# A change to a kernel

A Trainium2 kernel in Tile. Each change is traced through the code before it is run; then its result is given, and at the end why.

## The inputs

From the reference program:

~~~python
kernel_name = 'mk_adj_preln_d2_adj_512_5e125e'
~~~

The reference program's inputs, by name, type and shape:

~~~text
x: float32 [128, 128, 512]
adj: float32 [128, 128, 128]
L0_gnn_W1: float32 [1024, 512]
L0_gnn_b1: float32 [1024]
L0_gnn_gamma: float32 [1024]
L0_gnn_beta: float32 [1024]
L0_gnn_W2: float32 [512, 1024]
L0_gnn_b2: float32 [512]
L1_gnn_W: float32 [512, 1024]
~~~

## The kernel

This version passes the check below.

~~~python
from contextlib import ExitStack
import concourse.bass as bass
import concourse.tile as tile
from concourse import mybir
from concourse._compat import with_exitstack
FP = mybir.dt.float32
FR = mybir.dt.float32r
AF = mybir.ActivationFunctionType
ALU = mybir.AluOpType
AX = mybir.AxisListType
PSUM = bass.MemoryType.PSUM
DRAM = bass.MemoryType.DRAM
EPS_LN = 1e-5
EPS_DEG = 1e-6
TINY = 1.1754943508222875e-38
DOWN = 1.0 - 2.0**-13
ONE_UP = 1.0 + 2.0**-12
@with_exitstack
def gnn_kernel(
    ctx: ExitStack,
    tc: tile.TileContext,
    x: bass.AP,
    adj: bass.AP,
    w1t: bass.AP,
    b1: bass.AP,
    gamma: bass.AP,
    beta: bass.AP,
    w2t: bass.AP,
    b2: bass.AP,
    wt: bass.AP,
    out: bass.AP,
):
    nc = tc.nc
    N, C, D = x.shape
    DH = w1t.shape[1]
    P = 128
    B = 32
    Q = P // B
    KD, KH = D // P, DH // P
    assert C == P and D == 512 and DH == 2 * D
    ADD, SUB, MUL, MAX, AND = ALU.add, ALU.subtract, ALU.mult, ALU.max, ALU.bitwise_and
    copy = nc.scalar.activation
    HALVES = slice(0, 512), slice(512, 1024)
    const = ctx.enter_context(tc.tile_pool(name="const", bufs=1))
    left = ctx.enter_context(tc.tile_pool(name="left", bufs=1))
    pool = ctx.enter_context(tc.tile_pool(name="pool", bufs=1))
    dram = ctx.enter_context(tc.tile_pool(name="dram", bufs=3, space=DRAM))
    psum = ctx.enter_context(tc.tile_pool(name="psum", bufs=6, space=PSUM))
    def bank(name):
        return psum.tile([P, 512], FP, tag="w", name=name)
    def small_bank(name):
        return psum.tile([P, 512], FP, tag="n", name=name, bufs=2)
    b1_bc = const.tile([P, DH], FP, name="b1_bc")
    b2_bc = const.tile([P, D], FP, name="b2_bc")
    c0 = const.tile([P, D], FP, name="c0")
    gb = const.tile([P, 2, KH], FP, name="gb")
    eps = const.tile([P, 1], FP, name="eps")
    eps_root = const.tile([P, 1], FP, name="eps_root")
    nc.vector.memset(eps, EPS_LN)
    class Half:
        def __init__(self, name):
            self.name = name
            self.raw = const.tile([P, KD, 512], FP, tag=name + "d", name=name + "r")
            self.h, self.l = (const.tile([P, KD, 512], FP, tag=name + m, name=name + m).bitcast(FR)
                              for m in "hl")
            self.d = None
        def up(self, i, eng=nc.scalar):
            t = self.raw[:, 2 * i : 2 * i + 2]
            if eng is nc.scalar:
                copy(t, t, AF.Copy, scale=4096.0)
            else:
                eng.tensor_scalar(t, t, 4096.0, None, MUL)
        def high(self, i):
            c = slice(2 * i, 2 * i + 2)
            copy(self.h[:, c], self.raw[:, c], AF.Copy, scale=DOWN / 4096.0)
        def low(self, i):
            c = slice(2 * i, 2 * i + 2)
            nc.vector.scalar_tensor_tensor(self.l[:, c], self.h[:, c], -4096.0, self.raw[:, c], MUL, ADD)
        def rest(self, i, eng=nc.vector):
            if self.d is None:
                self.d = const.tile([P, KD, 512], FP, tag=self.name + "d", name=self.name + "d").bitcast(FR)
            c = slice(2 * i, 2 * i + 2)
            eng.tensor_tensor(self.d[:, c], self.l[:, c], self.h[:, c], SUB)
    w1, w2, w3 = ([Half(f"w{n}{i}") for i in range(2)] for n in (1, 2, 3))
    def load_w1(half, i):
        src = w1t.rearrange("(k p) h -> p k h", p=P)
        c = slice(2 * i, 2 * i + 2)
        nc.sync.dma_start(out=w1[half].raw[:, c], in_=src[:, c, HALVES[half]])
    def load_w2(half):
        src = w2t.rearrange("(j k a) o -> j a k o", j=Q, a=B)
        for j in range(Q):
            nc.sync.dma_start(out=w2[half].raw[B * j : B * (j + 1)],
                              in_=src[j, :, KD * half : KD * (half + 1)])
    def load_w3(half):
        src = wt.rearrange("(n j k a) o -> n j a k o", n=2, j=Q, a=B)
        for j in range(Q):
            nc.sync.dma_start(out=w3[half].raw[B * j : B * (j + 1)], in_=src[1 - half, j])
    def scale_w2(k, eng):
        t = w2[k // KD].raw[:, k % KD]
        if eng is nc.scalar:
            copy(t, t, AF.Copy, scale=vector_of(1, k))
        else:
            eng.tensor_scalar(t, t, vector_of(1, k), None, MUL)
    def load_bias(dst, src):
        nc.sync.dma_start(out=dst, in_=src.partition_broadcast(P))
    def load_affine():
        for j in range(Q):
            for i, v in enumerate((beta, gamma)):
                nc.gpsimd.dma_start(
                    out=gb[B * j : B * (j + 1), i].rearrange("a (l m) -> a l m", m=2),
                    in_=v.rearrange("(l a) (j m) -> j a l m", a=B, j=Q)[j])
        nc.gpsimd.tensor_scalar(gb[:, 1], gb[:, 1], 4096.0, None, MUL)
    def vector_of(i, k):
        c = 2 * (k % 4) + k // 4
        return gb[:, i, c : c + 1]
    BETA = []
    def beta_row(k):
        if not BETA:
            BETA.append(bank("pc"))
        nc.tensor.matmul(BETA[0], vector_of(0, k).to_broadcast([P, P]), w2[k // KD].raw[:, k % KD],
                         start=(k == 0), stop=(k == KH - 1))
    def beta_out():
        nc.vector.tensor_copy(c0, BETA[0])
    X, ADJ, ADJB, ANT = {}, {}, {}, {}
    def load_blocks(dst, src, queue=nc.sync):
        for j in range(Q):
            queue.dma_start(
                out=dst[B * j : B * (j + 1)].rearrange("b (i a) -> b i a", a=B),
                in_=src.rearrange("(i b) (j a) -> j b i a", b=B, a=B)[j],
            )
    def load_x(g):
        X[g] = pool.tile([P, D], FP, tag="x", name="x_t", bufs=6)
        nc.sync.dma_start(out=X[g], in_=x[g])
    def load_adj(g):
        ADJ[g] = pool.tile([P, P], FP, tag="adj", name="adj_t")
        nc.sync.dma_start(out=ADJ[g], in_=adj[g])
    def load_adjb(g, queue=nc.sync):
        ADJB[g] = pool.tile([P, P], FP, tag="adjb", name="adjb", bufs=2)
        load_blocks(ADJB[g], adj[g], queue)
    STATS = {}
    def sums(key, src, junk, width, func=AF.Identity):
        STATS[key] = t = pool.tile([P, 8], FP, tag=f"st{key[0]}", name="st", bufs=2)
        copy(junk, src, func, accum_out=t[:, 0:1])
        copy(t[:, 1:2], t[:, 0:1], AF.Copy, scale=-1.0 / width)
    def spread(key, src, junk, width):
        t = STATS[key]
        copy(junk, src, AF.Square, bias=t[:, 1:2], accum_out=t[:, 2:3])
        copy(t[:, 3:4], t[:, 2:3], AF.Sqrt, bias=eps, scale=1.0 / width)
    def scales(g, kind):
        t = STATS[kind, g]
        nc.vector.reciprocal(t[:, 4:5], t[:, 3:4])
        nc.vector.tensor_tensor(t[:, 5:6], t[:, 1:2], t[:, 4:5], MUL)
    def normalise(key, dst, src, func):
        t = STATS.pop(key)
        copy(dst, src, func, bias=t[:, 5:6], scale=t[:, 4:5])
    SB, HT, S, DN, H0, Z, PZ, SPLIT = ({} for _ in range(8))
    def mean_operator(g):
        a = ADJ.pop(g)
        deg = pool.tile([P, 1], FP, tag="deg", name="deg", bufs=2)
        nc.vector.tensor_reduce(deg, a, AX.X, ADD)
        nc.vector.tensor_scalar(deg, deg, EPS_DEG, 1.0 / 4096.0, MAX, MUL)
        nc.vector.reciprocal(deg, deg)
        nc.vector.tensor_scalar(a, a, deg, None, MUL)
        ADJ[g] = a
    def mean_out(g):
        ANT[g] = trip_out(ADJ.pop(g), "an")
    def mean_in(g):
        d = ANT[g]
        ANT[g] = pool.tile([P, P], FP, tag="anb", name="anb")
        load_blocks(ANT[g], d)
    def mean_transpose(g):
        anb = ANT[g]
        full = pool.tile([P, P], FP, tag="ant", name="ant")
        nc.vector.transpose(full, anb)
        parts = pool.tile([P, 3, P], FP, tag="anp", name="anp").bitcast(FR)
        ANT[g] = h, l, d = [parts[:, i] for i in range(3)]
        copy(h, full, AF.Copy, scale=DOWN / 4096.0)
        def rest():
            nc.vector.scalar_tensor_tensor(l, h, -4096.0, full, MUL, ADD)
            nc.vector.scalar_tensor_tensor(d, h, -4097.0, full, MUL, ADD)
        SPLIT["an", g] = rest
    def mean_rest(g):
        SPLIT.pop(("an", g))()
    def incidence(g):
        HT[g] = at = pool.tile([P, P], FP, tag="ht", name="adjt")
        nc.vector.transpose(at, ADJB.pop(g))
        SB[g] = sb = pool.tile([P, P + 1], FP, tag="sb", name="sb")
        nc.vector.tensor_copy(sb[:, P : P + 1], at[:, 0:1])
        nc.vector.tensor_scalar(at, at, 0.0, None, ALU.not_equal)
        cnt = pool.tile([P, 1], FP, tag="cnt", name="cnt", bufs=2)
        nc.vector.tensor_reduce(cnt, at, AX.X, ADD)
        nc.vector.tensor_scalar(cnt, cnt, 1.0, None, MAX)
        nc.vector.reciprocal(cnt, cnt)
        nc.vector.tensor_scalar(sb[:, :P], at, cnt, None, MUL)
    def node_matrix(g):
        ps = small_bank("ps_s")
        nc.tensor.matmul(ps[:, : P + 1], HT.pop(g), SB.pop(g), start=True, stop=True)
        s = pool.tile([P, P + 1], FP, tag="s", name="s", bufs=4)
        copy(s, ps[:, : P + 1], AF.Copy)
        S[g] = s[:, :P]
        inv = pool.tile([P, 1], FP, tag="inv", name="inv", bufs=2)
        w = s[:, P : P + 1]
        nc.vector.tensor_scalar(inv, w, TINY, None, MAX)
        nc.vector.reciprocal(inv, inv)
        DN[g] = dn = pool.tile([P, 2], FP, tag="dinv", name="dinv", bufs=6)
        nc.vector.scalar_tensor_tensor(dn[:, 0:1], w, 0.0, inv, ALU.is_gt, MUL)
        nc.vector.tensor_scalar(dn[:, 1:2], dn[:, 0:1], ONE_UP, None, MUL)
    def x_sums(g, tag="B"):
        H0[g] = pool.tile([P, D], FP, tag=tag, name="h0")
        sums((1, g), X[g], H0[g], D)
        spread((1, g), X[g], H0[g], D)
    def x_norm(g):
        normalise((1, g), H0[g], X[g], AF.Relu)
    def residual(g, eng=nc.gpsimd):
        eng.tensor_tensor(X[g], X[g], H0[g], ADD)
        eng.tensor_tensor(X[g], X[g], b2_bc, ADD)
    def conv1_nodes(g):
        PZ[g] = z = small_bank("pz")
        for k in range(KD):
            nc.tensor.matmul(z[:, k * P : (k + 1) * P], H0[g][:, k * P : (k + 1) * P], S[g],
                             start=True, stop=True)
    def conv1_high(g, early=False):
        if early:
            z = [left.tile([P, KD, P], FP, tag=f"h{i}", name="z") for i in (1, 2, 3)]
        else:
            z = left.tile([P, 3, KD, P], FP, tag="z", name="z")
            z = [z[:, i] for i in range(3)]
        z = [v.bitcast(FR) for v in z]
        h, l, d = (v.rearrange("p k c -> p (k c)") for v in z)
        pz = PZ.pop(g)
        copy(h, pz, AF.Copy, scale=DOWN)
        Z[g] = [lambda k, v=v: v[:, k, :] for v in z]
        def low():
            nc.vector.tensor_tensor(l, pz, h, SUB)
        def rest():
            nc.vector.scalar_tensor_tensor(d, h, 2.0**-12, l, MUL, SUB)
        PZ[g] = low, rest
    def conv1_low(g):
        PZ[g][0]()
    def conv1_rest(g):
        PZ.pop(g)[1]()
    def product(left, halves, main, name):
        kk = KD * len(halves)
        def right(m, k):
            return getattr(halves[k // KD], "hld"[m])[:, k % KD, :]
        pm, pd = bank(name + "m"), bank(name + "d")
        for i in range(2):
            for k in range(kk):
                nc.tensor.matmul(pm, left[i](k), right(i, k), start=(i == 0 and k == 0),
                                 stop=(i == 1 and k == kk - 1))
        main(pm)
        for k in range(kk):
            nc.tensor.matmul(pd, left[2](k), right(2, k), start=(k == 0),
                             stop=(k == kk - 1), skip_group_check=True)
        return pd
    R, PR, NT, N_LEFT, G, PG, PY, H3, H3T, H_LEFT, GB, PB, OP = ({} for _ in range(13))
    def conv1_weights(g, half):
        PR[g, half] = product(Z[g], w1[half : half + 1], lambda pm: PY.update({(g, half): pm}), "r")
    def conv1_main(g, half):
        if half == 0:
            R[g] = pool.tile([P, DH], FP, tag="r", name="r")
        copy(R[g][:, HALVES[half]], PY.pop((g, half)), AF.Copy, scale=DN[g][:, 1:2])
    def conv1_out(g, half, eng=nc.gpsimd):
        cols = HALVES[half]
        r, dn = R[g][:, cols], DN[g]
        nc.vector.scalar_tensor_tensor(r, PR.pop((g, half)), dn[:, 0:1], r, MUL, ADD)
        eng.tensor_tensor(r, r, b1_bc[:, cols], ADD)
    def inner_sums(g):
        sums((2, g), R[g], R[g], DH, AF.Relu)
        spread((2, g), R[g], pool.tile([P, DH], mybir.dt.bfloat16, tag="junk", name="junk"), DH)
    def inner_norm(g):
        normalise((2, g), R[g], R[g], AF.Identity)
    def trip_out(src, name):
        d = dram.tile(list(src.shape), FP, tag=name + "d", name=name + "_scratch")
        nc.sync.dma_start(out=d, in_=src)
        return d
    def trip_in(d, tag, name):
        width = d.shape[1]
        t = (left if tag == "t2" else pool).tile([P, Q, width // P, B], FP, tag=tag, name=name + "b")
        for j in range(Q):
            nc.sync.dma_start(out=t[B * j : B * (j + 1)].rearrange("b i k a -> b i (k a)"),
                              in_=d.rearrange("(i b) (j e) -> j b i e", b=B, j=Q)[j])
        return t
    def turned(t, tag, name):
        nt = left.tile([P, t.shape[2], P], FP, tag=tag, name=name + "t")
        nc.vector.transpose(nt.rearrange("p k (i b) -> p k i b", b=B),
                            t.rearrange("p i k a -> p k i a"))
        return nt
    def inner_out(g):
        NT[g] = trip_out(R.pop(g), "n")
    def inner_in(g):
        NT[g] = trip_in(NT[g], "t2", "n")
    def split_high(key, a, tags):
        h, l, d = ([list(a.shape), FP, tag, key[0] + m] for tag, m in zip(tags, "hld"))
        def part(shape, dtype, tag, name):
            return left.tile(shape, dtype, tag=tag, name=name).bitcast(FR)
        h = part(*h)
        copy(h, a, AF.Copy, scale=DOWN)
        def low(eng=nc.gpsimd):
            SPLIT[key] = part(*l)
            eng.tensor_tensor(SPLIT[key], a, h, SUB)
        def rest():
            low = SPLIT.pop(key)
            t = part(*d)
            nc.vector.scalar_tensor_tensor(t, h, 2.0**-12, low, MUL, SUB)
            return [lambda k, v=v: v[:, k] for v in (h, low, t)] if len(a.shape) > 2 else (h, low, t)
        return low, rest
    def inner_turn(g):
        NT[g] = turned(NT[g], "t1", "n")
    def inner_high(g):
        NT[g] = split_high(("n", g), NT[g], ("t3", "t2", "t1"))
    def inner_low(g, *eng):
        NT[g][0](*eng)
    def inner_rest(g):
        N_LEFT[g] = NT.pop(g)[1]()
    def conv2_weights(g):
        PG[g] = product(N_LEFT.pop(g), w2, lambda pm: PY.update({g: pm}), "g")
    def conv2_main(g):
        G[g] = t = pool.tile([P, D], FP, tag="A", name="g")
        copy(t, PY.pop(g), AF.Copy, scale=ONE_UP)
    def conv2_weights_out(g):
        nc.vector.tensor_tensor(G[g], PG.pop(g), G[g], ADD)
    def conv2_bias(g, eng=nc.gpsimd):
        eng.tensor_tensor(G[g], G[g], c0, ADD)
    def conv2_nodes(g):
        PY[g] = py = small_bank("py")
        nc.tensor.matmul(py, S.pop(g), G.pop(g), start=True, stop=True)
    def conv2_out(g):
        nc.vector.scalar_tensor_tensor(X[g], PY.pop(g), DN.pop(g)[:, 0:1], X[g], MUL, ADD)
    def layer1_sums(g):
        H3[g] = pool.tile([P, D], FP, tag="A", name="h3")
        sums((3, g), X[g], H3[g], D)
    def layer1_spread(g):
        spread((3, g), X[g], H3[g], D)
    def layer1_norm(g):
        normalise((3, g), H3[g], X[g], AF.Relu)
    def layer1_trip_out(g):
        H3T[g] = trip_out(H3.pop(g), "h")
    def layer1_trip_in(g):
        H3T[g] = trip_in(H3T[g], "hbt", "h")
    def layer1_turn(g):
        H3T[g] = turned(H3T[g], "h1", "h")
    def layer1_high(g):
        H3T[g] = split_high(("h", g), H3T[g], ("h2", "h3", "h1"))
    def layer1_low(g):
        H3T[g][0](nc.vector)
    def layer1_rest(g):
        H_LEFT[g] = H3T.pop(g)[1]()
    def layer1_mean(g):
        GB[g] = t = pool.tile([P, D], FP, tag="B", name="gb_t")
        PB[g] = product(H_LEFT[g], w3[:1],
                        lambda pm: copy(t, pm, AF.Copy, scale=ONE_UP), "b")
    def layer1_mean_out(g):
        nc.vector.tensor_tensor(GB[g], PB.pop(g), GB[g], ADD)
    def layer1_mean_high(g):
        GB[g] = split_high(("b", g), GB[g], ("h2", "h3", "h1"))
    def layer1_mean_low(g):
        GB[g][0]()
    def layer1_mean_rest(g):
        GB[g] = GB[g][1]()
    def layer1_self(g):
        OP[g] = product(H_LEFT.pop(g), w3[1:], lambda pm: PB.update({g: pm}), "a")
    def layer1_self_main(g):
        o = pool.tile([P, D], FP, tag="hbt", name="o")
        copy(o, PB.pop(g), AF.Copy, scale=ONE_UP)
        OP[g] = o, OP[g]
    def aggregate(g):
        for i, (left, right) in enumerate(zip(ANT.pop(g), GB.pop(g))):
            nc.tensor.matmul(OP[g] if i == 2 else PB[g], left, right, start=False, stop=i > 0,
                             skip_group_check=True)
    def finish(g):
        o, pd = OP.pop(g)
        nc.vector.tensor_tensor(o, pd, o, ADD)
        nc.vector.scalar_tensor_tensor(X[g], o, 0.0, X[g], MAX, ADD)
        nc.sync.dma_start(out=out[g], in_=X.pop(g))
    def step(s, extra={}, done=()):
        def do(f, g, *a):
            if 0 <= g < N and f not in done:
                f(g, *a)
            for x in extra.get(f.__name__ + "".join(map(str, a)), ()):
                x()
        do(layer1_turn, s - 3)
        do(scales, s + 1, 1)
        do(layer1_self_main, s - 4)
        do(layer1_high, s - 3)
        do(x_norm, s + 1)
        do(conv2_bias, s - 2)
        do(layer1_low, s - 3)
        do(layer1_rest, s - 3)
        do(finish, s - 4)
        do(load_x, s + 2)
        do(conv1_weights, s, 0)
        do(conv1_main, s, 0)
        do(conv1_out, s, 0)
        do(residual, s + 1)
        do(mean_operator, s - 2)
        do(mean_out, s - 2)
        do(conv1_weights, s, 1)
        do(conv1_main, s, 1)
        do(conv1_out, s, 1)
        do(node_matrix, s + 1)
        do(conv2_nodes, s - 2)
        do(conv2_out, s - 2)
        do(conv1_nodes, s + 1)
        do(inner_turn, s - 1)
        do(layer1_sums, s - 2)
        do(inner_high, s - 1)
        do(inner_low, s - 1)
        do(layer1_spread, s - 2)
        do(scales, s - 2, 3)
        do(conv1_high, s + 1)
        do(layer1_mean, s - 3)
        do(layer1_norm, s - 2)
        do(layer1_trip_out, s - 2)
        do(conv1_low, s + 1)
        do(layer1_mean_out, s - 3)
        do(layer1_mean_high, s - 3)
        do(layer1_mean_low, s - 3)
        do(conv1_rest, s + 1)
        do(mean_transpose, s - 3)
        do(layer1_self, s - 3)
        do(inner_sums, s)
        do(inner_rest, s - 1)
        do(layer1_trip_in, s - 2)
        do(mean_rest, s - 3)
        do(mean_in, s - 2)
        do(layer1_mean_rest, s - 3)
        do(scales, s, 2)
        do(incidence, s + 2)
        do(inner_norm, s)
        do(inner_out, s)
        do(conv2_weights, s - 1)
        do(aggregate, s - 3)
        do(load_adjb, s + 4)
        do(load_adj, s - 1)
        do(inner_in, s)
        do(conv2_main, s - 1)
        do(x_sums, s + 2)
        do(conv2_weights_out, s - 1)
    def head():
        copy(eps_root, eps, AF.Sqrt)
        load_x(0)
        load_adjb(0, nc.scalar)
        for half in range(2):
            for i in range(2):
                load_w1(half, i)
        load_affine()
        load_x(1)
        load_adjb(1)
        load_bias(b1_bc, b1)
        for half in range(2):
            load_w2(half)
        load_bias(b2_bc, b2)
        load_x(2)
        load_adjb(2)
        load_adj(0)
        x_sums(0)
        w1[0].up(0)
        w1[0].high(0)
        scales(0, 1)
        x_norm(0)
        w1[0].up(1)
        w1[0].high(1)
        incidence(0)
        w1[0].low(0)
        node_matrix(0)
        conv1_nodes(0)
        w1[0].low(1)
        w1[1].up(0)
        w1[1].high(0)
        w1[0].rest(0)
        conv1_high(0)
        conv1_low(0)
        conv1_rest(0)
        w1[0].rest(1)
        w1[1].up(1)
        w1[1].high(1)
        w1[1].low(0)
        x_sums(1, "A")
        scales(1, 1)
        w1[1].low(1)
        incidence(1)
        x_norm(1)
        conv1_weights(0, 0)
        conv1_main(0, 0)
        for k in range(2):
            beta_row(k)
            scale_w2(k, nc.scalar)
        w1[1].rest(0)
        w1[1].rest(1)
        node_matrix(1)
        conv1_nodes(1)
        conv1_weights(0, 1)
        conv1_high(1, True)
        conv1_low(1)
        conv1_rest(1)
        conv1_main(0, 1)
        for k in range(2, 4):
            beta_row(k)
        conv1_weights(1, 0)
        conv1_out(0, 0, nc.vector)
        for k in range(2, 4):
            scale_w2(k, nc.vector)
        for i in range(2):
            w2[0].high(i)
        conv1_out(0, 1, nc.vector)
        load_adjb(3)
        load_w3(0)
        load_w3(1)
        for k in range(4, 8):
            beta_row(k)
        conv1_weights(1, 1)
        inner_sums(0)
        w2[0].low(0)
        w2[0].low(1)
        residual(0)
        for k in range(4, 6):
            scale_w2(k, nc.vector)
        scales(0, 2)
        inner_norm(0)
        inner_out(0)
        for k in range(6, 8):
            scale_w2(k, nc.vector)
        incidence(2)
        x_sums(2)
        scales(2, 1)
        w2[1].high(0)
        w2[1].low(0)
        x_norm(2)
        node_matrix(2)
        conv1_nodes(2)
        w2[1].high(1)
        w2[1].low(1)
        conv1_high(2)
        conv1_low(2)
        conv1_rest(2)
        conv1_main(1, 0)
        conv1_main(1, 1)
        beta_out()
        inner_in(0)
        load_x(3)
        load_adjb(4)
        load_x(4)
        load_adjb(5)
        inner_turn(0)
        inner_high(0)
        w3[0].up(0)
        w3[0].high(0)
        conv1_out(1, 0, nc.vector)
        inner_low(0, nc.vector)
        conv1_out(1, 1, nc.vector)
        conv1_weights(2, 0)
        conv1_weights(2, 1)
        for i in range(2):
            w2[0].rest(i)
        residual(1)
        inner_sums(1)
        w2[1].rest(0)
        scales(1, 2)
        inner_norm(1)
        inner_out(1)
        w3[0].up(1)
        w3[0].high(1)
        w2[1].rest(1)
        inner_rest(0)
        conv2_weights(0)
        residual(2)
        incidence(3)
        x_sums(3)
        scales(3, 1)
        x_norm(3)
        node_matrix(3)
        conv1_nodes(3)
        conv2_main(0)
        conv2_weights_out(0)
        conv2_bias(0, nc.vector)
        conv2_nodes(0)
        conv1_high(3, True)
        conv1_main(2, 0)
        conv1_main(2, 1)
        conv1_low(3)
        conv1_rest(3)
        conv1_weights(3, 0)
        conv1_weights(3, 1)
        inner_in(1)
        conv2_out(0)
        conv1_out(2, 0, nc.vector)
        layer1_sums(0)
        layer1_spread(0)
        inner_turn(1)
        conv1_out(2, 1, nc.vector)
        inner_high(1)
        scales(0, 3)
        inner_low(1, nc.vector)
        layer1_norm(0)
        layer1_trip_out(0)
        w3[0].low(0)
        w3[1].up(0)
        w3[1].high(0)
        inner_rest(1)
        conv2_weights(1)
        inner_sums(2)
        w3[0].low(1)
        scales(2, 2)
        conv2_main(1)
        inner_norm(2)
        conv2_weights_out(1)
        conv2_bias(1, nc.vector)
        conv2_nodes(1)
        conv2_out(1)
        inner_out(2)
        layer1_trip_in(0)
        mean_operator(0)
        mean_out(0)
        load_adj(1)
        w3[1].low(0)
        w3[1].up(1)
        w3[1].high(1)
        w3[1].low(1)
        residual(3)
        incidence(4)
        layer1_turn(0)
        layer1_high(0)
        layer1_low(0)
        layer1_rest(0)
        w3[0].rest(0)
        w3[0].rest(1)
        inner_in(2)
        mean_in(0)
        w3[1].rest(0)
        w3[1].rest(1)
        load_adjb(6)
        x_sums(4)
    with tc.manual_schedule():
        head()
        step(3, done=(conv1_weights, conv2_bias, conv2_nodes, conv2_out,
                      layer1_turn, layer1_high, layer1_low, layer1_rest))
        for s in range(4, N + 4):
            step(s)
_OUT = ((128, 128, 512), "float32")
def kernel(x, adj, L0_gnn_W1, L0_gnn_b1, L0_gnn_gamma, L0_gnn_beta, L0_gnn_W2, L0_gnn_b2, L1_gnn_W):
    import numpy as np
    import concourse.bacc as bacc
    from concourse.bass_utils import run_bass_kernel_spmd
    given = {
        "x": np.asarray(x),
        "adj": np.asarray(adj),
        "w1t": np.asarray(L0_gnn_W1).T,
        "b1": np.asarray(L0_gnn_b1),
        "gamma": np.asarray(L0_gnn_gamma).reshape(-1, 128).T,
        "beta": np.asarray(L0_gnn_beta).reshape(-1, 128).T,
        "w2t": np.asarray(L0_gnn_W2).T,
        "b2": np.asarray(L0_gnn_b2),
        "wt": np.asarray(L1_gnn_W).T,
    }
    nc = bacc.Bacc("TRN2", target_bir_lowering=False, num_devices=1)
    arrays, args = {}, []
    for name, a in given.items():
        a = np.ascontiguousarray(a)
        arrays[f"in_{name}_dram"] = a
        args.append(nc.dram_tensor(f"in_{name}_dram", a.shape, mybir.dt.from_np(a.dtype), kind="ExternalInput").ap())
    shape, dtype = _OUT
    args.append(nc.dram_tensor("out_dram", shape, mybir.dt.from_np(np.dtype(dtype)), kind="ExternalOutput").ap())
    with tile.TileContext(nc) as tc:
        gnn_kernel(tc, *args)
    r = run_bass_kernel_spmd(nc, [arrays], core_ids=[0])
    return r.results[0]["out_dram"]
~~~

## The check

Each version is built for the chip and then run in the instruction-level simulator with its race detector on. The run must end, and the outputs must be finite and agree with the reference within bounds. A version can fail by a data race, a semaphore race, a deadlock, NaN or inf, wrong values, a read of memory that it has not written, or a refusal by the build. The simulator fills memory that was never written with NaN and refuses most reads of bytes that still belong to an earlier tile. Tile gives a tile its slot at its first write; tiles of one tag take their slots in the order in which the code first writes them, while other ready work may be reordered; a deadlock over slots is found when the kernel is built. The race detector takes semaphore waits and drains, with what follows from them, as order. Queue order serves between TensorE's matmuls and transposes, except in the row-tile case below; on another engine it does not order a compute instruction's write after an earlier compute instruction's read, whatever the distance. It also counts as data races, when nothing orders them, two engines on one PSUM bank and 32-partition quadrant, reads included; two matmuls from different row tiles of one tiling mode into one bank and quadrant; and two Pool instructions in which different Q7 cores both read or both write the same 16 partitions, the cores being counted from each operand's start partition. A wait on an engine's compute instruction covers its earlier compute instructions. Most reads of SBUF or PSUM bytes last written under another tensor's name are refused, padding included.

## Change 1, to the kernel above

~~~diff
--- before.py
+++ after.py
@@ -198,8 +198,10 @@
         s = pool.tile([P, P + 1], FP, tag="s", name="s", bufs=4)
         copy(s, ps[:, : P + 1], AF.Copy)
         S[g] = s[:, :P]
+        DN[g] = s[:, P : P + 1]
+    def node_scale(g):
         inv = pool.tile([P, 1], FP, tag="inv", name="inv", bufs=2)
-        w = s[:, P : P + 1]
+        w = DN[g]
         nc.vector.tensor_scalar(inv, w, TINY, None, MAX)
         nc.vector.reciprocal(inv, inv)
         DN[g] = dn = pool.tile([P, 2], FP, tag="dinv", name="dinv", bufs=6)
@@ -347,7 +349,7 @@
     def layer1_rest(g):
         H_LEFT[g] = H3T.pop(g)[1]()
     def layer1_mean(g):
-        GB[g] = t = pool.tile([P, D], FP, tag="B", name="gb_t")
+        GB[g] = t = pool.tile([P, D], FP, tag="junk", name="gb_t")
         PB[g] = product(H_LEFT[g], w3[:1],
                         lambda pm: copy(t, pm, AF.Copy, scale=ONE_UP), "b")
     def layer1_mean_out(g):
@@ -371,71 +373,72 @@
     def finish(g):
         o, pd = OP.pop(g)
         nc.vector.tensor_tensor(o, pd, o, ADD)
-        nc.vector.scalar_tensor_tensor(X[g], o, 0.0, X[g], MAX, ADD)
-        nc.sync.dma_start(out=out[g], in_=X.pop(g))
+        nc.vector.scalar_tensor_tensor(o, o, 0.0, X.pop(g), MAX, ADD)
+        nc.sync.dma_start(out=out[g], in_=o)
     def step(s, extra={}, done=()):
         def do(f, g, *a):
             if 0 <= g < N and f not in done:
                 f(g, *a)
             for x in extra.get(f.__name__ + "".join(map(str, a)), ()):
                 x()
+        do(mean_in, s - 3)
+        do(load_adj, s - 2)
         do(layer1_turn, s - 3)
-        do(scales, s + 1, 1)
         do(layer1_self_main, s - 4)
         do(layer1_high, s - 3)
-        do(x_norm, s + 1)
         do(conv2_bias, s - 2)
         do(layer1_low, s - 3)
         do(layer1_rest, s - 3)
         do(finish, s - 4)
-        do(load_x, s + 2)
+        do(load_x, s + 3)
         do(conv1_weights, s, 0)
         do(conv1_main, s, 0)
         do(conv1_out, s, 0)
-        do(residual, s + 1)
-        do(mean_operator, s - 2)
-        do(mean_out, s - 2)
         do(conv1_weights, s, 1)
         do(conv1_main, s, 1)
+        do(node_matrix, s + 1)
         do(conv1_out, s, 1)
-        do(node_matrix, s + 1)
         do(conv2_nodes, s - 2)
         do(conv2_out, s - 2)
         do(conv1_nodes, s + 1)
+        do(conv1_high, s + 1)
         do(inner_turn, s - 1)
         do(layer1_sums, s - 2)
         do(inner_high, s - 1)
         do(inner_low, s - 1)
         do(layer1_spread, s - 2)
         do(scales, s - 2, 3)
-        do(conv1_high, s + 1)
-        do(layer1_mean, s - 3)
+        do(conv1_low, s + 1)
+        do(node_scale, s + 1)
+        do(conv1_rest, s + 1)
+        do(x_sums, s + 2)
         do(layer1_norm, s - 2)
         do(layer1_trip_out, s - 2)
-        do(conv1_low, s + 1)
+        do(scales, s + 2, 1)
+        do(layer1_mean, s - 3)
         do(layer1_mean_out, s - 3)
         do(layer1_mean_high, s - 3)
         do(layer1_mean_low, s - 3)
-        do(conv1_rest, s + 1)
+        do(residual, s + 2)
+        do(x_norm, s + 2)
         do(mean_transpose, s - 3)
         do(layer1_self, s - 3)
         do(inner_sums, s)
         do(inner_rest, s - 1)
         do(layer1_trip_in, s - 2)
         do(mean_rest, s - 3)
-        do(mean_in, s - 2)
         do(layer1_mean_rest, s - 3)
         do(scales, s, 2)
         do(incidence, s + 2)
+        do(mean_operator, s - 2)
+        do(mean_out, s - 2)
         do(inner_norm, s)
         do(inner_out, s)
         do(conv2_weights, s - 1)
         do(aggregate, s - 3)
         do(load_adjb, s + 4)
-        do(load_adj, s - 1)
         do(inner_in, s)
         do(conv2_main, s - 1)
-        do(x_sums, s + 2)
         do(conv2_weights_out, s - 1)
     def head():
         copy(eps_root, eps, AF.Sqrt)
@@ -464,6 +467,7 @@
         incidence(0)
         w1[0].low(0)
         node_matrix(0)
+        node_scale(0)
         conv1_nodes(0)
         w1[0].low(1)
         w1[1].up(0)
@@ -489,6 +493,7 @@
         w1[1].rest(0)
         w1[1].rest(1)
         node_matrix(1)
+        node_scale(1)
         conv1_nodes(1)
         conv1_weights(0, 1)
         conv1_high(1, True)
@@ -528,6 +533,7 @@
         w2[1].low(0)
         x_norm(2)
         node_matrix(2)
+        node_scale(2)
         conv1_nodes(2)
         w2[1].high(1)
         w2[1].low(1)
@@ -570,6 +576,7 @@
         scales(3, 1)
         x_norm(3)
         node_matrix(3)
+        node_scale(3)
         conv1_nodes(3)
         conv2_main(0)
         conv2_weights_out(0)
@@ -612,7 +619,7 @@
         layer1_trip_in(0)
         mean_operator(0)
         mean_out(0)
-        load_adj(1)
+        load_x(5)
         w3[1].low(0)
         w3[1].up(1)
         w3[1].high(1)
@@ -626,11 +633,13 @@
         w3[0].rest(0)
         w3[0].rest(1)
         inner_in(2)
-        mean_in(0)
         w3[1].rest(0)
         w3[1].rest(1)
         load_adjb(6)
         x_sums(4)
+        scales(4, 1)
+        x_norm(4)
+        residual(4)
     with tc.manual_schedule():
         head()
         step(3, done=(conv1_weights, conv2_bias, conv2_nodes, conv2_out,
~~~

### Trace

1. The hunks, in the diff's order.
 - `node_matrix` now stores `DN[g] = s[:, P : P + 1]`. A new `node_scale` does the `inv`/`dinv` work on VectorE (tags `inv`, `dinv`, `s`).
 - `layer1_mean`: `gb_t` moves from tag `B` to tag `junk`.
 - `finish`: the last vector op writes `o` instead of `X[g]`, and the output DMA reads `o` (tags `hbt`, `x`).
 - `step`: `mean_in` goes to s-3 at the top and `load_adj` to s-2. `load_x` goes from s+2 to s+3. `scales(…,1)`, `x_norm` and `residual` go to s+2, after `x_sums`. `conv1_high`, `conv1_low` and `conv1_rest` are moved, `node_scale` is inserted, and `mean_operator` and `mean_out` move later (tags `x`, `B`, `adj`, `anb`, PSUM tags `w`, `n`).
 - `head`: `node_scale(0..3)` is added, `load_adj(1)` becomes `load_x(5)`, `mean_in(0)` is dropped, and `scales(4, 1)`, `x_norm(4)`, `residual(4)` are appended.

2. `node_scale`: does `w = DN[g]` read written bytes? `copy(s, ps[:, : P + 1], AF.Copy)` writes all 129 columns, so column P is written under the name `s`. In the head, `node_scale` directly follows `node_matrix`. In a step, `node_matrix(s+1)` precedes `node_scale(s+1)`. The first reader of `DN[s+1]` as `dn` is `conv1_main` in the next step, which uses `[:, 1:2]`, after the tuple is the two-column `dinv` tile. In the head, `conv1_main(0, 0)` follows `node_scale(0)`. Closed.

3. `dinv` has 6 buffers. At step s the graphs from s-2 to s+1 are live before `conv2_out(s-2)` pops one, so four are in use. `s` has 4 buffers: `node_matrix(s+1)` runs before `conv2_nodes(s-2)`, giving live graphs s-2, s-1, s, s+1, which is exactly four. The slot for s+1 belonged to s-3, whose `conv2_nodes` ran in step s-1. `DN`'s view into `s` is replaced within the same step. Closed.

4. `gb_t` in tag `junk`: 512 fp32 are 2048 bytes and `[P, 1024]` bf16 is 2048 bytes, so the slot does not grow. `gb_t` is written by `layer1_mean`, updated in `layer1_mean_out`, read in `layer1_mean_high` and last read in `layer1_mean_low`. `inner_sums(s)`, which writes the other `junk`, comes later in the step. The split's `rest` uses only `h` and `low`. The two uses alternate and the slot is free each time.

5. Tag `B`, one buffer: `x_sums(s+2)` writes `h0` after `conv1_nodes(s+1)` read the previous one. `residual` and `x_norm` of s+2 follow. But the new step order puts `residual(s+2)` before `x_norm(s+2)`. Does residual then add the wrong H0? `x_sums` leaves in `H0[g]` the output of the `AF.Square` junk pass, and `residual` does `X[g] + H0[g]`. At step 3, `residual(5)` is written before `x_norm(5)`, so X[5] would receive squared deviations and `x_norm` would then normalise the modified X. Nothing reverses that under the manual order, since dependencies follow the written order. This is a finite wrong-values fault, provided the run gets that far. The head's `x_norm(4)` then `residual(4)` is in the right order.

6. Tag `x`: `bufs=6`, untouched by any hunk. Head loads: `load_x(0)`, `(1)`, `(2)`, `(3)`, `(4)`, and now `(5)`. All six slots are taken. Which tile is released first? X[0] is written by `residual(0)` and `conv2_out(0)`, read by `layer1_sums(0)` and `layer1_norm(0)`, and last read by `finish(0)` through `X.pop(g)`. `finish` runs at `s - 4`, so `finish(0)` is in step 4.

7. Step 3, first trip: `finish` gets g = -1 and is skipped. `do(load_x, s + 3)` gives `load_x(6)`, with 6 < 128 and not in `done`. This is the seventh tile of a six-slot tag and its first write is the DMA on `nc.sync`. It needs X[0]'s slot, which is free only after `finish(0)` in step 4. Before the change, step 3 loaded X[5] and step 4 ran `finish(0)` before loading X[6], which fitted exactly.

8. Can `finish(0)` run while `load_x(6)` waits? The sync queue after `load_x(6)` in step 3 holds `layer1_trip_out(1)` and `layer1_trip_in(1)`. The schedule is manual, so those DMAs are issued after `load_x(6)`, whose wait stands on the issuing sequencer; the Trainium skill's DMA page says that a semaphore wait for a DMA happens there before dispatch. VectorE in step 4 has `layer1_turn(1)` before `finish(0)`, and `layer1_turn(1)` reads the tile that `layer1_trip_in(1)` fills. So `finish(0)` is behind `layer1_turn(1)`, which needs `layer1_trip_in(1)`, which is behind `load_x(6)`, which needs `finish(0)`. The cycle is closed.

9. A second path confirms it. `conv2_main(2)` at the end of step 3 writes `G` in tag `A`, one buffer, held by `H3[1]` until `layer1_trip_out(1)` has read it. ScalarE runs `layer1_self_main(0)`, whose `o` is an input of `finish(0)`, only after `conv2_main(2)`. This too hangs on a sync DMA behind `load_x(6)`. Moving `mean_in(0)` ahead of `load_x(6)` spares only the mean operand and breaks neither path.

10. Later trips: at step s the live X before `load_x(s+3)` are s-3 to s+2, after `finish(s-4)` released one. That is six, and the load makes seven: s+3 takes the slot of s-3, which is not finished until step s+1. The over-subscription therefore repeats in every step until the loads run out at graph 127.

11. Remaining places, briefly. `adj`, one buffer: `load_adj(s-2)` comes before `mean_operator(s-2)`, and `mean_out` of s-3 was in the previous step, so it is free. `anb`: `mean_in(s-3)` follows the previous step's `mean_out(s-3)` and precedes `mean_transpose(s-3)`. `finish` writing `o` in place over its own input is elementwise at the same indices, and `hbt` is next written by `layer1_trip_in(s-2)`, ordered after the output DMA by the slot release. The PSUM tag `n` keeps `ps_s`, `py`, `pz` in turn with two buffers, and each is read out before its slot comes round.

12. Weighing. The residual/norm swap of step 5 would give wrong numbers from graph 5 on, but needs a run that ends. The slot cycle of steps 7 and 8 is certain on every schedule that keeps the written order, and a deadlock over slots is found when the kernel is built, before any value is computed. The forecast is a deadlock on the seventh `x` tile.

Verdict before the run: it deadlocks (chance of passing: 2 in 100).

### Result

The version deadlocked.

~~~text
DeadlockException: Deadlock detected!
Tile x_t_731 (needed by I-732, InstDMACopy from kernel.py::133) is waiting for a slot of tag 'x' of pool 'pool' (bufs=6); all of that tag's slots are held by x_t_117, x_t_134, x_t_400, x_t_407, x_t_671, x_t_97.
Tile g_904 (needed by I-905, InstActivation from kernel.py::322) is waiting for a slot of tag 'A' of pool 'pool' (bufs=1); all of that tag's slots are held by h3_753.
Tile rm_948 (needed by I-950, InstMatmult from kernel.py::251) is waiting for a slot of tag 'w' of pool 'psum' (bufs=6); all of that tag's slots are held by ad_813, am_812, gd_866, gm_865, rd_931, rm_930.
If the tiles on a line above must be live at the same time, raise bufs= for their tag or give some of them another tag.
  line 673, in kernel: with tile.TileContext(nc) as tc:
~~~

## Trying a fix

Steps 6 to 8 and 10 found this fault: `x_t_731` is the seventh `x` tile, from `load_x(6)`, against bufs=6; `g_904` and `rm_948` wait behind it. A repair must load each graph after `finish` frees a slot. The second fault, in step 5, is mended too.

~~~diff
--- before.py
+++ after.py
@@ -391,5 +391,5 @@
         do(layer1_rest, s - 3)
         do(finish, s - 4)
-        do(load_x, s + 3)
+        do(load_x, s + 2)
         do(conv1_weights, s, 0)
         do(conv1_main, s, 0)
@@ -420,6 +420,6 @@
         do(layer1_mean_high, s - 3)
         do(layer1_mean_low, s - 3)
+        do(x_norm, s + 2)
         do(residual, s + 2)
-        do(x_norm, s + 2)
         do(mean_transpose, s - 3)
         do(layer1_self, s - 3)
@@ -643,5 +643,5 @@
     with tc.manual_schedule():
         head()
-        step(3, done=(conv1_weights, conv2_bias, conv2_nodes, conv2_out,
+        step(3, done=(load_x, conv1_weights, conv2_bias, conv2_nodes, conv2_out,
                       layer1_turn, layer1_high, layer1_low, layer1_rest))
         for s in range(4, N + 4):
~~~

Step 3 loads nothing, since the head holds X[0] to X[5]; step 4 loads X[6] after `finish(0)`, and every later step holds six. A seventh buffer needs 2048 bytes, while the tiles leave less than that per partition. `residual` now adds the normalised `H0`. The risk is another fault that the deadlock hid among the moved calls; a recount of tags `B`, `junk`, `adj`, `anb`, `s` and `n` shows none. Chance of passing: 90 in 100.

The patched version passed the check.

The run confirms that the deadlock is gone; the patched version was not run on a chip. The patch cures the fault but gives up the earlier load in the steps. Dropping the head's `load_x(5)` would serve instead of the `done` hunk. No run tested the `residual` hunk alone. "Step 3 loads nothing" holds for `x` tiles alone, "every later step holds six" ends with X[127], and "load each graph" means graph 6 onwards.

## Why change 1 failed

The rule that decides comes from the check's text and the code: under `tc.manual_schedule()`, a first write beyond a tag's `bufs` needs a release that does not itself stand behind that write. Before the change, the head stopped at graph 4 and `load_x(s + 2)` followed `finish(s - 4)`, so each new tile found a slot. A second rule follows from the code, though no run showed its fault: `residual` has to read `H0` after `x_norm` has written it.

On a chip. The build stops while the instructions are being ordered, so no program exists and nothing reaches a chip.

The trace in hindsight. Step 9's path through tag `A` agrees with the message, where `g_904` waits on `h3_753`. Step 3 is false where it says of `dinv` "so four are in use": `node_scale` now comes after `conv2_out(s-2)`, so before that pop only s-2, s-1 and s hold `dinv` tiles. The count is three, while `DN[s+1]` is still a view into `s`. Step 5's second fault, `residual(s+2)` before `x_norm(s+2)`, follows from the code, but its effect was not run; the patched version has the two the right way round.

To carry over. When a prefetch is moved a step earlier under a manual schedule, count the live tiles of its tag at the new first write against `bufs`, head loads included. Then check whether the release that it needs stands behind work queued after that write.
